# A change to a kernel

A Trainium2 kernel in raw Bass. Each change is traced through the code before it is run; then its result is given, and at the end why.

## The inputs

From the reference program:

~~~python
kernel_name = 'mk_gnn_ffn_d1_gnn_r8_83c27e'
~~~

The reference program's inputs, by name, type and shape:

~~~text
x: float32 [6250, 512]
src: int32 [100000]
dst: int32 [100000]
edge_weight: float32 [100000]
L0_gnn_Wl: float32 [3, 512, 512]
L0_gnn_Wr: float32 [3, 512, 512]
L0_gnn_b: float32 [3, 512]
L0_ffn_W1: float32 [512, 512]
L0_ffn_b1: float32 [512]
L0_ffn_W2: float32 [512, 512]
L0_ffn_b2: float32 [512]
~~~

## The kernel

This version passes the check below. Lines that stand in the diff are not repeated here, as marked.

~~~python
from contextlib import ExitStack
import concourse.bass as bass
from concourse import mybir
P = 128
NODES = 6250
EDGES = 100000
D = 512
KT = D // P
LAYERS = 3
TILES = -(-NODES // P)
ROWS = TILES * P
CPG = 4
GROUPS = -(-EDGES // (P * CPG))
# ... lines 14 to 20 stand in the diff
EPS = 1e-5
assert GROUPS % 2 == 0 and TILES % BATCH == 0 and BATCHES % 2 == 1 and PAIRS <= P
ALU = mybir.AluOpType
ACT = mybir.ActivationFunctionType
AXX = mybir.AxisListType.X
F32 = mybir.dt.float32
F32R = mybir.dt.float32r
# ... lines 28 to 33 stand in the diff
        def sb(name, shape, dt=F32):
            return ctx.enter_context(nc.sbuf_tensor(name, shape, dt))
        def psum(name, shape):
            return ctx.enter_context(nc.psum_tensor(name, shape, F32))
        def sem(name):
            return ctx.enter_context(nc.semaphore(name))
        z = [nc.dram_tensor(f"z{i}", (ROWS, D), F32).ap() for i in range(LAYERS + 1)]
        table_dram = nc.dram_tensor("table_dram", (2, GROUPS), F32).ap()
        z_tiles = [zi.rearrange("(t p) d -> t p d", p=P) for zi in z]
        z_batches = z[0].rearrange("(g t p) d -> g p t d", t=BATCH, p=P)
# ... lines 44 to 50 stand in the diff
        idx = sb("idx", [P, 2, CPG], I32)
        rows = sb("rows", [P, 2 * CPG, D])
        msg_hi = sb("msg_hi", [P, 2 * CPG, D], F32R)
        msg_lo = sb("msg_lo", [P, 2 * CPG, D], F32R)
        onehot = sb("onehot", [P, 2, CPG, P], F32R)
        wl = sb("wl", [P, KT, D])
        wr = sb("wr", [P, KT, D])
        bias = sb("bias", [1, D])
# ... lines 59 to 90 stand in the diff
        meanT_ps = psum("meanT_ps", [P, KT, P])
        zT_ps = psum("zT_ps", [P, KT, P])
        dense_ps = psum("dense_ps", [P, D])
        hid_ps = psum("hid_ps", [P, KT, P])
        s_xin = [sem(f"s_xin{i}") for i in range(2)]
        s_z0 = [sem(f"s_z0{i}") for i in range(2)]
        s_norm = sem("s_norm")
        s_var = sem("s_var")
        s_rstd = sem("s_rstd")
        s_stat = sem("s_stat")
        s_cleared = sem("s_cleared")
        s_edges = sem("s_edges")
        s_consts = sem("s_consts")
        s_vconst = sem("s_vconst")
        s_reach = sem("s_reach")
        s_tab = sem("s_tab")
        s_tab_dma = sem("s_tab_dma")
        s_ffn_w = sem("s_ffn_w")
        s_mask = sem("s_mask")
        s_table = sem("s_table")
        s_idx = sem("s_idx")
        s_rows = [sem(f"s_rows{i}") for i in range(2 * CPG)]
        s_hi = sem("s_hi")
        s_lo = sem("s_lo")
        s_onehot = sem("s_onehot")
        s_visit = sem("s_visit")
# ... lines 117 to 122 stand in the diff
        s_zT_ps = sem("s_zT_ps")
        s_zT = sem("s_zT")
        s_meanT_ps = sem("s_meanT_ps")
        s_meanT = sem("s_meanT")
        s_dense = sem("s_dense")
        s_zout = sem("s_zout")
        s_zstored = sem("s_zstored")
        s_fxz = [sem(f"s_fxz{i}") for i in range(2)]
        s_fstat = sem("s_fstat")
        s_res = sem("s_res")
        s_fn = sem("s_fn")
        s_fT_ps = sem("s_fT_ps")
        s_fT = sem("s_fT")
        s_hid_ps = sem("s_hid_ps")
        s_hid = sem("s_hid")
        s_y = sem("s_y")
        s_reset = sem("s_reset")
        s_sum = sem("s_sum")
        s_out = [sem(f"s_out{i}") for i in range(2)]
        s_passed = {e: sem(f"s_passed_{e}") for e in ("sp", "pool", "pe", "dve")}
# ... lines 143 to 148 stand in the diff
        fsum = [rows[:, 6 + i, :] for i in range(2)]
        def tile_of(tiles, t):
            return tiles[bass.ds(t, 1)].rearrange("a p d -> (a p) d")
        def table(eng, tab, i, lo, hi):
            return eng.value_load(tab[0:1, bass.ds(i, 1)], min_val=lo, max_val=hi)
        def first_tile(eng, g):
            return table(eng, first_i, g, 0, LAST_TILE)
        def end_tile(eng, g):
            return table(eng, end_i, g + 1, 1, TILES)
        def last_tile_before(eng, g):
            return table(eng, end_i, g, 1, TILES) - 1
        def settled_range(eng, p):
# ... lines 161 to 168 stand in the diff
            sp.dma_start(src_cols[:], src).then_inc(s_edges, 16)
            sp.dma_start(dst_i[:], dst).then_inc(s_edges, 16)
            sp.dma_start(w_cols[:], weight).then_inc(s_edges, 16)
            for g in range(2, BATCHES):
                sp.wait_ge(s_norm, BATCH * (g - 1))
                load_batch(g, g % 2)
            sp.wait_ge(s_tab, 5)
            for i in range(2):
                sp.dma_start(table_dram[i].rearrange("(p two) -> p two", two=2), reach[0:PAIRS, i, :]).then_inc(s_tab_dma, 16)
            sp.wait_ge(s_tab_dma, 32)
            for i in range(2):
                sp.dma_start(lo_hi[0:1, i, :], table_dram[i:i + 1, :]).then_inc(s_tab_dma, 16)
            for kt in range(KT):
# ... lines 182 to 212 stand in the diff
                    sp.wait_ge(s_res, 2 * u + i + 1)
                    load_ffn(2 * u + i + 2, i)
                    store_ffn(2 * u + i, i)
            for t in range(TILES - 3, TILES):
                if t + 2 < TILES:
# ... lines 218 to 237 stand in the diff
                if g >= 2:
# ... lines 239 to 253 stand in the diff
                        for k in range(CPG):
                            slot = par * CPG + k
                            chunk = layer * CHUNKS + p * (2 * CPG) + slot
                            pool.wait_ge(s_lo, chunk + 1)
                            pool.sem_inc(s_passed["pool"])
                            nc.gpsimd.indirect_dma_start(
                                out=rows[:, slot, :], out_offset=None, in_=z[layer],
                                in_offset=bass.IndirectOffsetOnAxis(ap=idx[:, par, k:k + 1], axis=0),
                            ).then_inc(s_rows[slot], 16)
            with pool.Fori(0, TILES) as t:
                pool.wait_ge(s_var, t + BATCHES + 1)
                nc.gpsimd.tensor_tensor(rstd[:, 0:1], veps[:, 0:1], half[:, 0:1], ALU.pow).then_inc(s_rstd, 1)
        @block.scalar
# ... lines 267 to 273 stand in the diff
                store_z0(g, g % 2)
            act.wait_ge(s_z0[0], 16 * (BATCHES // 2 + 1))
            act.wait_ge(s_z0[1], 16 * (BATCHES // 2))
            act.wait_ge(s_vconst, 5)
            act.wait_ge(s_edges, 48)
# ... lines 279 to 293 stand in the diff
                with act.Fori(0, PAIRS) as p:
                    for par in range(2):
                        group = layer * GROUPS + 2 * p + par
                        act.wait_ge(s_group, group + 1)
                        for k in range(CPG):
                            slot = par * CPG + k
                            act.wait_ge(s_rows[slot], 16 * (layer * PAIRS + p + 1))
# ... lines 301 to 321 stand in the diff
                                         bias=b1_cols[:, m:m + 1]).then_inc(s_hid, 1)
            copy_fT(0)
            with act.Fori(0, LAST_TILE) as t:
                gelu(t)
                copy_fT(t + 1)
            gelu(LAST_TILE)
        @block.tensor
# ... lines 329 to 408 stand in the diff
                        last = nc.tensor.matmul(hid_ps[:, m, :], w1[:, at:at + P], zT[:, kt, :],
# ... lines 410 to 418 stand in the diff
                last.then_inc(s_y, 1)
            transposes(0)
            with pe.Fori(0, LAST_TILE) as t:
                first_products(t)
                transposes(t + 1)
                second_products(t)
            first_products(LAST_TILE)
            second_products(LAST_TILE)
# ... lines 427 to 437 stand in the diff
                ins.then_inc(s_tab, 1)
                dve.wait_ge(s_tab, chain[0])
            dve.wait_ge(s_reach, 16)
            link(nc.vector.tensor_reduce(reach[0:PAIRS, 0, :], reach_src, AXX, ALU.min))
            link(nc.vector.tensor_reduce(reach[0:PAIRS, 1, :], reach_src, AXX, ALU.max))
            link(nc.vector.tensor_copy(reach_i[0:PAIRS], reach[0:PAIRS]))
            link(nc.vector.tensor_scalar(reach_i[0:PAIRS], reach_i[0:PAIRS], 7, None, ALU.arith_shift_right))
            link(nc.vector.tensor_copy(reach[0:PAIRS], reach_i[0:PAIRS]))
            dve.wait_ge(s_edges, 48)
            nc.vector.tensor_copy(dst_cols[:], dst_i).then_inc(s_vconst, 1)
            dve.wait_ge(s_vconst, 5)
# ... lines 449 to 455 stand in the diff
                dve.wait_ge(s_stat, BATCH * (2 * g + 2))
# ... lines 457 to 463 stand in the diff
            link(nc.vector.tensor_copy(first_i[:], lo_hi[:, 0, :]))
            link(nc.vector.memset(end_i[:, 0:1], 1))
            link(nc.vector.tensor_scalar(lo_hi[:, 1, :], lo_hi[:, 1, :], 1.0, None, ALU.add))
            link(nc.vector.tensor_copy(end_i[:, 1:GROUPS + 1], lo_hi[:, 1, :]))
            link(nc.vector.tensor_reduce(least[:, 0, :], lo_hi[:, 0, :].rearrange("a (p two) -> a p two", two=2),
                                         AXX, ALU.min))
            step, side = 1, 0
            while step < PAIRS:
                a, z = least[:, side, :], least[:, 1 - side, :]
                link(nc.vector.tensor_tensor(z[:, 0:PAIRS - step], a[:, 0:PAIRS - step], a[:, step:PAIRS], ALU.min))
                link(nc.vector.tensor_copy(z[:, PAIRS - step:PAIRS], a[:, PAIRS - step:PAIRS]))
                step, side = 2 * step, 1 - side
            link(nc.vector.memset(settled[:, 0:2], 0))
            nc.vector.tensor_copy(settled[:, 2:PAIRS + 1], least[:, side, 1:PAIRS]).then_inc(s_table, 1)
            dve.wait_ge(s_table, 1)
# ... lines 479 to 561 stand in the diff
                nc.vector.bn_stats(stats[:, 0, :], res[i]).then_inc(s_fstat, 1)
                dve.wait_ge(s_fstat, 2 * t + 1)
                dve.sem_inc(s_passed["dve"])
# ... lines 565 to 577 stand in the diff
                norm(u, 1)
                add_residual(u, 0)
                norm(u + 1, 0)
                add_residual(u, 1)
            add_residual(TILES // 2, 0)
def kernel(x, src, dst, edge_weight, L0_gnn_Wl, L0_gnn_Wr, L0_gnn_b, L0_ffn_W1, L0_ffn_b1, L0_ffn_W2, L0_ffn_b2):
    import numpy as np
    import concourse.bacc as bacc
    from concourse.bass_utils import run_bass_kernel_spmd
    def columns(a, width, fill):
        a = np.asarray(a)
        return np.ascontiguousarray(np.pad(a, (0, width * P - EDGES), constant_values=fill).reshape(width, P).T)
    nodes = np.pad(np.asarray(x), ((0, ROWS - NODES), (0, 0)))
    arrays = {
        "x": nodes,
        "src": columns(src, IDX_COLS, 0),
        "dst": columns(dst, CHUNKS, -1),
        "dst_groups": np.pad(np.asarray(dst), (0, CHUNKS * P - EDGES), mode="edge").reshape(PAIRS, 2, CPG * P),
        "edge_weight": columns(edge_weight, CHUNKS, 0),
        "Wl": np.asarray(L0_gnn_Wl),
        "Wr": np.asarray(L0_gnn_Wr),
        "b": np.asarray(L0_gnn_b),
        "W1T": np.ascontiguousarray(np.asarray(L0_ffn_W1).T),
        "b1": np.ascontiguousarray(np.asarray(L0_ffn_b1).reshape(KT, P).T),
        "W2T": np.ascontiguousarray(np.asarray(L0_ffn_W2).T),
        "b2": np.asarray(L0_ffn_b2).reshape(1, D),
    }
    nc = bacc.Bacc("TRN2", target_bir_lowering=False, num_devices=1)
    args = [nc.dram_tensor(f"in_{name}", a.shape, mybir.dt.from_np(a.dtype), kind="ExternalInput").ap()
            for name, a in arrays.items()]
    result = nc.dram_tensor("out_0", (ROWS, D), F32, kind="ExternalOutput").ap()
    gnn_ffn_kernel(nc, *args, result)
    ran = run_bass_kernel_spmd(nc, [{f"in_{name}": a for name, a in arrays.items()}], core_ids=[0])
    return ran.results[0]["out_0"][:NODES]
~~~

## The check

Each version is built for the chip and then run in the instruction-level simulator with its race detector on. The run must end, and the outputs must be finite and agree with the reference within bounds. A version can fail by a data race, a semaphore race, a deadlock, NaN or inf, wrong values, a read of memory that it has not written, or a refusal by the build. The simulator fills memory that was never written with NaN and refuses most reads of bytes that still belong to an earlier tile.

## Change 1, to the kernel above

~~~diff
--- before.py
+++ after.py
@@ -14,7 +14,6 @@
 PAIRS = GROUPS // 2
 CHUNKS = GROUPS * CPG
 IDX_COLS = CHUNKS + 2 * CPG
-AGG = D + 2
 BATCH = 7
 BATCHES = TILES // BATCH
 LAST_TILE = TILES - 1
@@ -28,6 +27,8 @@
 I32 = mybir.dt.int32
 def tril_cols(kt):
     return D - kt * P
+def done(n):
+    return n + 1
 TRIL = [sum(tril_cols(j) for j in range(kt)) for kt in range(KT + 1)]
 def gnn_ffn_kernel(nc, x, src, dst, dst_groups, weight, Wl, Wr, b, W1T, b1, W2T, b2, out):
     with ExitStack() as ctx:
@@ -44,7 +45,10 @@
         x_batches = x.rearrange("(g t p) d -> g p t d", t=BATCH, p=P)
         x_tiles = x.rearrange("(t p) d -> t p d", p=P)
         out_tiles = out.rearrange("(t p) d -> t p d", p=P)
-        agg = sb("agg", [P, TILES, AGG])
+        agg = sb("agg", [P, TILES, D])
+        degree = sb("degree", [P, TILES, 2])
+        deg_tmp = sb("deg_tmp", [P, 2])
+        rdegree = sb("rdegree", [P, TILES])
         src_cols = sb("src_cols", [P, IDX_COLS], I32)
         dst_cols = sb("dst_cols", [P, CHUNKS])
         w_cols = sb("w_cols", [P, CHUNKS])
@@ -59,32 +63,28 @@
         w1 = sb("w1", [P, TRIL[KT]])
         w2 = sb("w2", [P, TRIL[KT]])
         b1_cols = sb("b1_cols", [P, KT])
-        b2_row = sb("b2_row", [1, D])
         zrow = sb("zrow", [P, D])
         mean = sb("mean", [P, D])
         meanT = sb("meanT", [P, KT, P])
         zT = sb("zT", [P, KT, P])
         zout = sb("zout", [P, D])
         ident = sb("ident", [P, P])
-        iota_i = sb("iota_i", [P, P], I32)
         iota = sb("iota", [P, P])
-        tile_i = sb("tile_i", [P, TILES], I32)
         tile_base = sb("tile_base", [P, TILES])
         ones_f = sb("ones_f", [P, P])
-        ones_r = sb("ones_r", [P, 2], F32R)
+        ones_r = sb("ones_r", [P, P], F32R)
+        bias_hi = sb("bias_hi", [1, D], F32R)
+        bias_lo = sb("bias_lo", [1, D], F32R)
         zero = sb("zero", [P, 1])
         half = sb("half", [P, BATCH])
         stats = sb("stats", [P, BATCH, 6])
         moments = sb("moments", [P, BATCH, 2])
         veps = sb("veps", [P, BATCH])
         rstd = sb("rstd", [P, BATCH])
-        degree = sb("degree", [P, 2])
         reach = sb("reach", [P, 2, 2])
         reach_i = sb("reach_i", [P, 2, 2], I32)
-        lo_hi = sb("lo_hi", [1, 2, GROUPS])
         first_i = sb("first_i", [1, GROUPS], I32)
         end_i = sb("end_i", [1, GROUPS + 1], I32)
-        least = sb("least", [1, 2, PAIRS])
         settled = sb("settled", [1, PAIRS + 1], I32)
         visit_ps = [psum(f"visit_ps{i}", [P, D]) for i in range(2)]
         deg_ps = [psum(f"deg_ps{i}", [P, D]) for i in range(2)]
@@ -117,6 +117,7 @@
         s_added = sem("s_added")
         s_group = sem("s_group")
         s_weights = sem("s_weights")
+        s_bias = sem("s_bias")
         s_zrow = sem("s_zrow")
         s_mean = sem("s_mean")
         s_deg = sem("s_deg")
@@ -143,6 +144,10 @@
         block = ctx.enter_context(nc.Block())
         reach_src = rows[0:PAIRS, 0:2, :].bitcast(I32)
         dst_i = rows[:, 2:4, :].rearrange("p a d -> p (a d)").bitcast(I32)[:, 0:CHUNKS]
+        lo_hi = rows[0:1, 4, 0:2 * GROUPS].rearrange("a (i g) -> a i g", i=2)
+        least = rows[0:1, 5, 0:2 * PAIRS].rearrange("a (i p) -> a i p", i=2)
+        iota_i = rows[:, 6, 0:P].bitcast(I32)
+        tile_i = rows[:, 7, 0:TILES].bitcast(I32)
         fx = [rows[:, i, :] for i in range(2)]
         fz = [rows[:, 2 + i, :] for i in range(2)]
         res = [rows[:, 4 + i, :] for i in range(2)]
@@ -161,8 +166,11 @@
             return table(eng, settled, p, 0, LAST_TILE), table(eng, settled, p + 1, 0, LAST_TILE)
         @block.sync
         def _(sp):
+            sp.sem_inc(s_zstored, 16)
+            for i in range(2):
+                sp.sem_inc(s_out[i], 16)
             def load_batch(g, parity):
-                sp.dma_start(agg[:, bass.ds(g * BATCH, BATCH), 0:D], x_batches[g]).then_inc(s_xin[parity], 16)
+                sp.dma_start(agg[:, g * BATCH:(g + 1) * BATCH, :], x_batches[g]).then_inc(s_xin[parity], 16)
             load_batch(0, 0)
             load_batch(1, 1)
             sp.dma_start(reach_src[:], dst_groups).then_inc(s_reach, 16)
@@ -182,31 +190,37 @@
                 for w, dram in ((w1, W1T), (w2, W2T)):
                     sp.dma_start(w[:, TRIL[kt]:TRIL[kt + 1]], dram[kt * P:(kt + 1) * P, kt * P:D]).then_inc(s_ffn_w, 16)
             sp.dma_start(b1_cols[:], b1).then_inc(s_ffn_w, 16)
-            sp.dma_start(b2_row[:], b2).then_inc(s_ffn_w, 16)
             for layer in range(LAYERS):
-                sp.wait_ge(s_dense, layer * TILES)
+                sp.wait_ge(s_dense, done(layer * TILES))
                 for kt in range(KT):
                     sp.dma_start(wl[:, kt, :], Wl[layer, kt * P:(kt + 1) * P, :]).then_inc(s_weights, 16)
                     sp.dma_start(wr[:, kt, :], Wr[layer, kt * P:(kt + 1) * P, :]).then_inc(s_weights, 16)
+                sp.wait_ge(s_bias, 2 * layer)
                 sp.dma_start(bias[:], b[layer:layer + 1, :]).then_inc(s_weights, 16)
                 sp.wait_ge(s_z0[0], 16 * (BATCHES // 2 + 1))
                 sp.wait_ge(s_z0[1], 16 * (BATCHES // 2))
-                sp.wait_ge(s_zstored, 16 * TILES * layer)
-                sp.sem_inc(s_passed["sp"])
-                with sp.Fori(0, TILES) as t:
-                    q = layer * TILES + t
-                    sp.wait_ge(s_zT_ps, q)
+                sp.wait_ge(s_zstored, 16 * done(layer * TILES))
+                def load_z(t):
+                    sp.wait_ge(s_zT_ps, done(layer * TILES + t))
                     sp.dma_start(zrow[:], tile_of(z_tiles[layer], t)).then_inc(s_zrow, 16)
-                    sp.wait_ge(s_zout, q + 1)
+                def store_z(t):
+                    sp.wait_ge(s_zout, done(layer * TILES + t + 1))
                     sp.dma_start(tile_of(z_tiles[layer + 1], t), zout[:]).then_inc(s_zstored, 16)
-            sp.wait_ge(s_zstored, 16 * TILES * LAYERS)
+                load_z(0)
+                with sp.Fori(0, LAST_TILE) as t:
+                    load_z(t + 1)
+                    store_z(t)
+                store_z(LAST_TILE)
+            sp.wait_ge(s_bias, 2 * LAYERS)
+            sp.dma_start(bias[:], b2).then_inc(s_weights, 16)
+            sp.wait_ge(s_zstored, 16 * done(TILES * LAYERS))
             def load_ffn(t, i):
                 sp.dma_start(fx[i], tile_of(x_tiles, t)).then_inc(s_fxz[i], 16)
                 sp.dma_start(fz[i], tile_of(z_tiles[LAYERS], t)).then_inc(s_fxz[i], 16)
             load_ffn(0, 0)
             load_ffn(1, 1)
             def store_ffn(t, i):
-                sp.wait_ge(s_sum, t + 1)
+                sp.wait_ge(s_sum, done(t + 1))
                 sp.dma_start(tile_of(out_tiles, t), fsum[i]).then_inc(s_out[i], 16)
             with sp.Fori(0, TILES // 2 - 1) as u:
                 for i in range(2):
@@ -218,20 +232,21 @@
                     sp.wait_ge(s_res, t + 1)
                     load_ffn(t + 2, t % 2)
                 store_ffn(t, t % 2)
-            sp.wait_ge(s_out[0], 16 * (TILES // 2 + 1))
-            sp.wait_ge(s_out[1], 16 * (TILES // 2))
+            sp.wait_ge(s_out[0], 16 * done(TILES // 2 + 1))
+            sp.wait_ge(s_out[1], 16 * done(TILES // 2))
         @block.gpsimd
         def _(pool):
-            nc.gpsimd.iota(iota_i[:], pattern=[[1, P]], base=0, channel_multiplier=0).then_inc(s_consts, 1)
-            nc.gpsimd.iota(tile_i[:], pattern=[[P, TILES]], base=0, channel_multiplier=0).then_inc(s_consts, 1)
+            nc.gpsimd.iota(iota_i, pattern=[[1, P]], base=0, channel_multiplier=0).then_inc(s_consts, 1)
+            nc.gpsimd.iota(tile_i, pattern=[[P, TILES]], base=0, channel_multiplier=0).then_inc(s_consts, 1)
             nc.gpsimd.memset(half[:], -0.5).then_inc(s_consts, 1)
+            nc.gpsimd.memset(degree[:], 0.0).then_inc(s_consts, 1)
             nc.gpsimd.memset(ones_f[:], 1.0).then_inc(s_consts, 1)
-            pool.wait_ge(s_consts, 4)
+            pool.wait_ge(s_consts, 5)
             nc.gpsimd.affine_select(out=ident[:], in_=ones_f[:], compare_op=ALU.is_equal, fill=0.0, base=0,
                                     pattern=[[-1, P]], channel_multiplier=1).then_inc(s_consts, 1)
             def clear(g, parity, turn):
                 pool.wait_ge(s_z0[parity], 16 * (turn + 1))
-                nc.gpsimd.memset(agg[:, bass.ds(g * BATCH, BATCH), :], 0.0).then_inc(s_cleared, 1)
+                nc.gpsimd.memset(agg[:, g * BATCH:(g + 1) * BATCH, :], 0.0).then_inc(s_cleared, 1)
             for g in range(BATCHES):
                 pool.wait_ge(s_var, g + 1)
                 nc.gpsimd.tensor_tensor(rstd[:], veps[:], half[:], ALU.pow).then_inc(s_rstd, 1)
@@ -239,15 +254,14 @@
                     clear(g - 2, g % 2, (g - 2) // 2)
             for g in range(BATCHES - 2, BATCHES):
                 clear(g, g % 2, g // 2)
-            pool.wait_ge(s_ffn_w, 16 * (2 * KT + 2))
+            pool.wait_ge(s_ffn_w, 16 * (2 * KT + 1))
             for kt in range(KT):
                 for w in (w1, w2):
                     diag = w[:, TRIL[kt]:TRIL[kt] + P]
                     nc.gpsimd.affine_select(out=diag, in_=diag, compare_op=ALU.is_ge, fill=0.0, base=0,
                                             pattern=[[1, P]], channel_multiplier=-1).then_inc(s_mask, 1)
             for layer in range(LAYERS):
-                pool.wait_ge(s_zstored, 16 * TILES * layer)
-                pool.sem_inc(s_passed["pool"])
+                pool.wait_ge(s_zstored, 16 * done(TILES * layer))
                 with pool.Fori(0, PAIRS) as p:
                     for par in range(2):
                         pool.wait_ge(s_idx, layer * (GROUPS + 2) + 2 * p + par + 1)
@@ -267,7 +281,7 @@
         def _(act):
             def store_z0(g, parity):
                 act.wait_ge(s_norm, BATCH * (g + 1))
-                act.dma_start(z_batches[g], agg[:, bass.ds(g * BATCH, BATCH), 0:D]).then_inc(s_z0[parity], 16)
+                act.dma_start(z_batches[g], agg[:, g * BATCH:(g + 1) * BATCH, :]).then_inc(s_z0[parity], 16)
             for g in range(BATCHES):
                 if g >= 2:
                     act.wait_ge(s_z0[g % 2], 16 * (g // 2))
@@ -279,15 +293,25 @@
             act.wait_ge(s_table, 1)
             def write_idx(g, par):
                 nc.scalar.copy(idx[:, par, :], src_cols[:, bass.ds(g * CPG, CPG)]).then_inc(s_idx, 1)
-            def dense_tile(q):
-                act.wait_ge(s_zT_ps, q + 1)
-                act.wait_ge(s_dense, q)
+            def copy_transposes(q):
+                act.wait_ge(s_zT_ps, done(q + 1))
+                act.wait_ge(s_dense, done(q))
                 nc.scalar.copy(zT[:], zT_ps[:]).then_inc(s_zT, 1)
-                act.wait_ge(s_meanT_ps, q + 1)
+                act.wait_ge(s_meanT_ps, done(q + 1))
                 nc.scalar.copy(meanT[:], meanT_ps[:]).then_inc(s_meanT, 1)
-                act.wait_ge(s_dense, q + 1)
-                act.wait_ge(s_zstored, 16 * q)
+            def relu(q):
+                act.wait_ge(s_dense, done(q + 1))
+                act.wait_ge(s_zstored, 16 * done(q))
                 nc.scalar.activation(zout[:], dense_ps[:], ACT.Relu).then_inc(s_zout, 1)
+            def dense_tile(layer, t):
+                q = layer * TILES + t
+                with act.If(t > 0):
+                    relu(q - 1)
+                with act.Else():
+                    pass
+                copy_transposes(q)
+            for s in (s_zT, s_meanT, s_zout, s_fT, s_hid):
+                act.sem_inc(s)
             for layer in range(LAYERS):
                 write_idx(0, 0)
                 write_idx(1, 1)
@@ -301,21 +325,21 @@
                             nc.scalar.activation(msg_hi[:, slot, :], rows[:, slot, :], ACT.Copy,
                                                  scale=w_cols[:, bass.ds(p * (2 * CPG) + slot, 1)]).then_inc(s_hi, 1)
                         write_idx(2 * p + par + 2, par)
-                        if par == 0:
-                            first, end = settled_range(act, p)
-                            with act.If(first < end):
-                                with act.Fori(first, end) as t:
-                                    dense_tile(layer * TILES + t)
-                            with act.Else():
-                                pass
+                    first, end = settled_range(act, p)
+                    with act.If(first < end):
+                        with act.Fori(first, end) as t:
+                            dense_tile(layer, t)
+                    with act.Else():
+                        pass
                 first = table(act, settled, PAIRS, 0, LAST_TILE)
                 with act.Fori(first, TILES) as t:
-                    dense_tile(layer * TILES + t)
+                    dense_tile(layer, t)
+                relu(layer * TILES + LAST_TILE)
             def copy_fT(t):
-                act.wait_ge(s_fT_ps, t + 1)
+                act.wait_ge(s_fT_ps, done(t + 1))
                 nc.scalar.copy(zT[:], zT_ps[:]).then_inc(s_fT, 1)
             def gelu(t):
-                act.wait_ge(s_y, t)
+                act.wait_ge(s_y, done(t))
                 act.wait_ge(s_hid_ps, t + 1)
                 for m in range(KT):
                     nc.scalar.activation(meanT[:, m, :], hid_ps[:, m, :], ACT.Gelu,
@@ -329,80 +353,102 @@
         def _(pe):
             pe.wait_ge(s_table, 1)
             pe.wait_ge(s_vconst, 5)
-            pe.wait_ge(s_consts, 5)
+            pe.wait_ge(s_consts, 6)
             visits = pe.alloc_register("pe_visits")
             before = pe.alloc_register("pe_before")
+            emptied = pe.alloc_register("pe_emptied")
             pe.reg_mov(visits, 0)
-            pe.reg_mov(before, 0)
-            def visit(par):
+            pe.reg_mov(before, done(0))
+            for s in (s_zT_ps, s_meanT_ps, s_dense, s_fT_ps, s_y):
+                pe.sem_inc(s)
+            def visit(par, with_degrees, group_ends):
                 pe.reg_add(visits, visits, 1)
                 pe.wait_ge(s_onehot, visits)
+                if with_degrees:
+                    for k in range(CPG):
+                        nc.tensor.matmul(deg_ps[par][:, 0:2], onehot[:, par, k, :], ones_r[:, 0:2],
+                                         start=(k == 0), stop=(k == CPG - 1))
                 for k in range(CPG):
-                    slot = par * CPG + k
-                    nc.tensor.matmul(visit_ps[par][:], onehot[:, par, k, :], msg_hi[:, slot, :],
-                                     start=(k == 0), stop=False)
-                    nc.tensor.matmul(visit_ps[par][:], onehot[:, par, k, :], msg_lo[:, slot, :],
-                                     start=False, stop=(k == CPG - 1))
-                    last = nc.tensor.matmul(deg_ps[par][:, 0:2], onehot[:, par, k, :], ones_r[:],
-                                            start=(k == 0), stop=(k == CPG - 1))
+                    last = nc.tensor.matmul(visit_ps[par][:], onehot[:, par, k, :], msg_hi[:, par * CPG + k, :],
+                                            start=(k == 0), stop=False)
+                if group_ends:
+                    last.then_inc(s_group, 1)
+                for k in range(CPG):
+                    last = nc.tensor.matmul(visit_ps[par][:], onehot[:, par, k, :], msg_lo[:, par * CPG + k, :],
+                                            start=False, stop=(k == CPG - 1))
                 last.then_inc(s_visit, 1)
-            def dense_tile(q):
-                pe.wait_ge(s_zT, q)
+            def transposes(q):
+                pe.wait_ge(s_zT, done(q))
                 pe.wait_ge(s_zrow, 16 * (q + 1))
                 for kt in range(KT):
                     last = nc.tensor.transpose(zT_ps[:, kt, :], zrow[:, kt * P:(kt + 1) * P], ident[:])
                 last.then_inc(s_zT_ps, 1)
-                pe.wait_ge(s_meanT, q)
+                pe.wait_ge(s_meanT, done(q))
                 pe.wait_ge(s_mean, q + 1)
                 for kt in range(KT):
                     last = nc.tensor.transpose(meanT_ps[:, kt, :], mean[:, kt * P:(kt + 1) * P], ident[:])
                 last.then_inc(s_meanT_ps, 1)
-                pe.wait_ge(s_zout, q)
-                nc.tensor.matmul(dense_ps[:], ones_f[0:1, :], bias[:], start=True, stop=False)
-                pe.wait_ge(s_zT, q + 1)
+            def products(q):
+                pe.wait_ge(s_zout, done(q))
+                for part in (bias_hi, bias_lo):
+                    nc.tensor.matmul(dense_ps[:], ones_r[0:1, :], part[:], start=(part is bias_hi), stop=False)
+                pe.wait_ge(s_zT, done(q + 1))
                 for kt in range(KT):
                     nc.tensor.matmul(dense_ps[:], zT[:, kt, :], wr[:, kt, :], start=False, stop=False)
-                pe.wait_ge(s_meanT, q + 1)
+                pe.wait_ge(s_meanT, done(q + 1))
                 for kt in range(KT):
                     last = nc.tensor.matmul(dense_ps[:], meanT[:, kt, :], wl[:, kt, :], start=False, stop=(kt == KT - 1))
                 last.then_inc(s_dense, 1)
             for layer in range(LAYERS):
                 pe.wait_ge(s_weights, 16 * (2 * KT + 1) * (layer + 1))
-                pe.sem_inc(s_passed["pe"])
+                pe.wait_ge(s_bias, 2 * (layer + 1))
                 with pe.Fori(0, PAIRS) as p:
                     for par in range(2):
                         group = layer * GROUPS + 2 * p + par
                         first, end = first_tile(pe, 2 * p + par), end_tile(pe, 2 * p + par)
                         pe.wait_ge(s_lo, (group + 3) * CPG)
                         pe.wait_ge(s_added, before)
-                        pe.reg_mov(before, visits)
-                        visit(par)
+                        pe.reg_add(before, visits, done(0))
                         with pe.If(first + 1 < end):
                             with pe.Fori(first + 1, end):
-                                pe.wait_ge(s_added, visits)
-                                visit(par)
+                                visit(par, layer == 0, False)
+                                pe.reg_add(emptied, visits, done(0))
+                                pe.wait_ge(s_added, emptied)
                         with pe.Else():
                             pass
+                        visit(par, layer == 0, True)
                         if par == 0:
                             first, end = settled_range(pe, p)
                             with pe.If(first < end):
-                                with pe.Fori(first, end) as t:
-                                    dense_tile(layer * TILES + t)
+                                with pe.If(first + 1 < end):
+                                    with pe.Fori(first, end - 1) as t:
+                                        transposes(layer * TILES + t)
+                                        products(layer * TILES + t)
+                                with pe.Else():
+                                    pass
+                                transposes(layer * TILES + end - 1)
+                            with pe.Else():
+                                pass
+                        else:
+                            with pe.If(first < end):
+                                products(layer * TILES + end - 1)
                             with pe.Else():
                                 pass
                 first = table(pe, settled, PAIRS, 0, LAST_TILE)
                 with pe.Fori(first, TILES) as t:
-                    dense_tile(layer * TILES + t)
+                    transposes(layer * TILES + t)
+                    products(layer * TILES + t)
             pe.wait_ge(s_mask, 2 * KT)
+            pe.wait_ge(s_bias, 2 * (LAYERS + 1))
             def transposes(t):
-                pe.wait_ge(s_fT, t)
+                pe.wait_ge(s_fT, done(t))
                 pe.wait_ge(s_fn, t + 1)
                 for kt in range(KT):
                     last = nc.tensor.transpose(zT_ps[:, kt, :], mean[:, kt * P:(kt + 1) * P], ident[:])
                 last.then_inc(s_fT_ps, 1)
             def first_products(t):
-                pe.wait_ge(s_hid, KT * t)
-                pe.wait_ge(s_fT, t + 1)
+                pe.wait_ge(s_hid, done(KT * t))
+                pe.wait_ge(s_fT, done(t + 1))
                 for m in range(KT):
                     for kt in range(m + 1):
                         at = TRIL[kt] + (m - kt) * P
@@ -410,9 +456,10 @@
                                                 start=(kt == 0), stop=(kt == m))
                 last.then_inc(s_hid_ps, 1)
             def second_products(t):
-                pe.wait_ge(s_sum, t)
-                nc.tensor.matmul(dense_ps[:], ones_f[0:1, :], b2_row[:], start=True, stop=False)
-                pe.wait_ge(s_hid, KT * (t + 1))
+                pe.wait_ge(s_sum, done(t))
+                for part in (bias_hi, bias_lo):
+                    nc.tensor.matmul(dense_ps[:], ones_r[0:1, :], part[:], start=(part is bias_hi), stop=False)
+                pe.wait_ge(s_hid, done(KT * (t + 1)))
                 for kt in range(KT):
                     last = nc.tensor.matmul(dense_ps[:, kt * P:D], meanT[:, kt, :], w2[:, TRIL[kt]:TRIL[kt + 1]],
                                             start=False, stop=(kt == KT - 1))
@@ -427,11 +474,11 @@
         @block.vector
         def _(dve):
             dve.wait_ge(s_consts, 2)
-            nc.vector.tensor_copy(iota[:], iota_i[:]).then_inc(s_vconst, 1)
-            nc.vector.tensor_copy(tile_base[:], tile_i[:]).then_inc(s_vconst, 1)
+            nc.vector.tensor_copy(iota[:], iota_i).then_inc(s_vconst, 1)
+            nc.vector.tensor_copy(tile_base[:], tile_i).then_inc(s_vconst, 1)
             nc.vector.memset(zero[:], 0.0).then_inc(s_vconst, 1)
-            dve.wait_ge(s_consts, 4)
-            nc.vector.tensor_copy(ones_r[:], ones_f[:, 0:2]).then_inc(s_vconst, 1)
+            dve.wait_ge(s_consts, 5)
+            nc.vector.tensor_copy(ones_r[:], ones_f[:]).then_inc(s_vconst, 1)
             chain = [0]
             def link(ins):
                 chain[0] += 1
@@ -449,7 +496,7 @@
             for g in range(BATCHES):
                 dve.wait_ge(s_xin[g % 2], 16 * (g // 2 + 1))
                 for j in range(BATCH):
-                    nc.vector.bn_stats(stats[:, j, :], agg[:, g * BATCH + j, 0:D]).then_inc(s_stat, 1)
+                    nc.vector.bn_stats(stats[:, j, :], agg[:, g * BATCH + j, :]).then_inc(s_stat, 1)
                 dve.wait_ge(s_stat, BATCH * (2 * g + 1))
                 for j in range(BATCH):
                     nc.vector.bn_aggr(moments[:, j, :], stats[:, j, :]).then_inc(s_stat, 1)
@@ -457,7 +504,7 @@
                 nc.vector.tensor_scalar(veps[:], moments[:, :, 1], EPS, None, ALU.add).then_inc(s_var, 1)
                 dve.wait_ge(s_rstd, g + 1)
                 for j in range(BATCH):
-                    row = agg[:, g * BATCH + j, 0:D]
+                    row = agg[:, g * BATCH + j, :]
                     nc.vector.tensor_scalar(row, row, moments[:, j, 0:1], rstd[:, j:j + 1],
                                             ALU.subtract, ALU.mult).then_inc(s_norm, 1)
             dve.wait_ge(s_tab_dma, 64)
@@ -479,83 +526,107 @@
             dve.wait_ge(s_cleared, BATCHES)
             dve.sem_inc(s_lo, 2 * CPG)
             dve.sem_inc(s_group, 2)
+            dve.sem_inc(s_added, 1)
+            dve.sem_inc(s_sum, 1)
             asked = dve.alloc_register("visits_asked")
             added = dve.alloc_register("visits_added")
             dve.reg_mov(asked, 0)
-            dve.reg_mov(added, 0)
+            dve.reg_mov(added, done(0))
+            def split_bias(row, n):
+                nc.vector.tensor_copy(bias_hi[:], row[:]).then_inc(s_bias, 1)
+                dve.wait_ge(s_bias, 2 * n + 1)
+                nc.vector.tensor_tensor(bias_lo[:], row[:], bias_hi[:].bitcast(F32), ALU.subtract).then_inc(s_bias, 1)
+            def low_parts(layer, p, par):
+                for k in range(CPG):
+                    slot = par * CPG + k
+                    chunk = p * (2 * CPG) + slot
+                    dve.wait_ge(s_hi, layer * CHUNKS + chunk + 1)
+                    nc.vector.scalar_tensor_tensor(
+                        out=msg_lo[:, slot, :], in0=rows[:, slot, :], scalar=w_cols[:, bass.ds(chunk, 1)],
+                        in1=msg_hi[:, slot, :].bitcast(F32), op0=ALU.mult, op1=ALU.subtract).then_inc(s_lo, 1)
             def match(t, p, par):
-                for k in range(CPG):
-                    last = nc.vector.tensor_scalar(onehot[:, par, k, :], iota[:], tile_base[:, bass.ds(t, 1)],
-                                                   dst_cols[:, bass.ds(p * (2 * CPG) + par * CPG + k, 1)],
-                                                   ALU.add, ALU.is_equal)
-                last.then_inc(s_onehot, 1)
+                dst4 = dst_cols[:, bass.ds(p * (2 * CPG) + par * CPG, CPG)].rearrange("p (k a) -> p k a", a=1)
+                nc.vector.scalar_tensor_tensor(
+                    out=onehot[:, par], in0=iota[:].rearrange("p (a c) -> p a c", a=1).broadcast_to([P, CPG, P]),
+                    scalar=tile_base[:, bass.ds(t, 1)], in1=dst4.broadcast_to([P, CPG, P]),
+                    op0=ALU.add, op1=ALU.is_equal).then_inc(s_onehot, 1)
                 dve.reg_add(asked, asked, 1)
-            def tile_agg(t, lo, hi):
-                return agg[:, bass.ds(t, 1), lo:hi].rearrange("p a d -> p (a d)")
-            def add_visit(t, par, group_ends):
+            def tile_of_agg(t):
+                return agg[:, bass.ds(t, 1), :].rearrange("p a d -> p (a d)")
+            def add_visit(t, par, with_degrees):
                 dve.wait_ge(s_added, added)
+                dve.wait_ge(s_visit, added)
                 dve.reg_add(added, added, 1)
-                dve.wait_ge(s_visit, added)
-                ins = nc.vector.tensor_tensor(tile_agg(t, 0, D), tile_agg(t, 0, D), visit_ps[par][:], ALU.add)
-                if group_ends:
-                    ins.then_inc(s_group, 1)
-                nc.vector.tensor_tensor(tile_agg(t, D, AGG), tile_agg(t, D, AGG), deg_ps[par][:, 0:2],
-                                        ALU.add).then_inc(s_added, 1)
-            def mean_tile(t, q):
+                if with_degrees:
+                    d = degree[:, bass.ds(t, 1), :].rearrange("p a d -> p (a d)")
+                    nc.vector.tensor_tensor(d, d, deg_ps[par][:, 0:2], ALU.add)
+                nc.vector.tensor_tensor(tile_of_agg(t), tile_of_agg(t), visit_ps[par][:], ALU.add).then_inc(s_added, 1)
+            def mean_tile(layer, t):
+                q = layer * TILES + t
                 dve.wait_ge(s_added, added)
-                nc.vector.tensor_scalar(degree[:, 0:1], tile_agg(t, D, D + 1), 1.0, None, ALU.max).then_inc(s_deg, 1)
-                dve.wait_ge(s_deg, 2 * q + 1)
-                nc.vector.reciprocal(degree[:, 1:2], degree[:, 0:1]).then_inc(s_deg, 1)
-                dve.wait_ge(s_deg, 2 * q + 2)
-                dve.wait_ge(s_meanT_ps, q)
-                nc.vector.tensor_scalar(mean[:], tile_agg(t, 0, D), degree[:, 1:2], None, ALU.mult).then_inc(s_mean, 1)
-                dve.wait_ge(s_mean, q + 1)
-                nc.vector.tensor_scalar(tile_agg(t, 0, AGG), zero[:].broadcast_to([P, AGG]), 0.0, None,
-                                        ALU.add).then_inc(s_reset, 1)
+                rd = rdegree[:, bass.ds(t, 1)]
+                if layer == 0:
+                    nc.vector.tensor_scalar(deg_tmp[:, 0:1], degree[:, bass.ds(t, 1), 0:1].rearrange("p a d -> p (a d)"),
+                                            1.0, None, ALU.max).then_inc(s_deg, 1)
+                    dve.wait_ge(s_deg, 3 * t + 1)
+                    nc.vector.reciprocal(deg_tmp[:, 1:2], deg_tmp[:, 0:1]).then_inc(s_deg, 1)
+                    dve.wait_ge(s_deg, 3 * t + 2)
+                    nc.vector.tensor_scalar(rd, deg_tmp[:, 1:2], 1.0, None, ALU.mult).then_inc(s_deg, 1)
+                    dve.wait_ge(s_deg, 3 * t + 3)
+                dve.wait_ge(s_meanT_ps, done(q))
+                nc.vector.tensor_scalar(mean[:], tile_of_agg(t), rd, None, ALU.mult).then_inc(s_mean, 1)
+                if layer < LAYERS - 1:
+                    dve.wait_ge(s_mean, q + 1)
+                    nc.vector.tensor_scalar(tile_of_agg(t), zero[:].broadcast_to([P, D]), 0.0, None,
+                                            ALU.add).then_inc(s_reset, 1)
             for layer in range(LAYERS):
-                dve.wait_ge(s_reset, layer * TILES)
-                dve.sem_inc(s_passed["dve"])
+                if layer:
+                    dve.wait_ge(s_reset, layer * TILES)
+                    dve.wait_ge(s_dense, done(layer * TILES))
+                dve.wait_ge(s_weights, 16 * (2 * KT + 1) * (layer + 1))
+                split_bias(bias, layer)
+                low_parts(layer, 0, 0)
                 with dve.Fori(0, PAIRS) as p:
                     for par in range(2):
                         first, end = first_tile(dve, 2 * p + par), end_tile(dve, 2 * p + par)
-                        for k in range(CPG):
-                            slot = par * CPG + k
-                            chunk = p * (2 * CPG) + slot
-                            dve.wait_ge(s_hi, layer * CHUNKS + chunk + 1)
-                            nc.vector.scalar_tensor_tensor(
-                                out=msg_lo[:, slot, :], in0=rows[:, slot, :], scalar=w_cols[:, bass.ds(chunk, 1)],
-                                in1=msg_hi[:, slot, :].bitcast(F32), op0=ALU.mult, op1=ALU.subtract).then_inc(s_lo, 1)
                         match(first, p, par)
                         before = last_tile_before(dve, 2 * p + par)
                         if par == 1:
-                            add_visit(before, 0, True)
+                            add_visit(before, 0, layer == 0)
+                            with dve.If(p < PAIRS - 1):
+                                low_parts(layer, (p + 1).with_bounds(min_val=1, max_val=PAIRS - 1), 0)
+                            with dve.Else():
+                                pass
                         else:
                             with dve.If(p > 0):
-                                add_visit(before, 1, True)
+                                add_visit(before, 1, layer == 0)
                             with dve.Else():
                                 pass
+                            settled_first, settled_end = settled_range(dve, p)
+                            with dve.If(settled_first < settled_end):
+                                with dve.Fori(settled_first, settled_end) as t:
+                                    mean_tile(layer, t)
+                            with dve.Else():
+                                pass
+                            low_parts(layer, p, 1)
                         with dve.If(first + 1 < end):
                             with dve.Fori(first + 1, end) as t:
                                 dve.wait_ge(s_visit, asked)
                                 match(t, p, par)
-                                add_visit(t - 1, par, False)
+                                add_visit(t - 1, par, layer == 0)
                         with dve.Else():
                             pass
-                        if par == 0:
-                            first, end = settled_range(dve, p)
-                            with dve.If(first < end):
-                                with dve.Fori(first, end) as t:
-                                    mean_tile(t, layer * TILES + t)
-                            with dve.Else():
-                                pass
-                add_visit(last_tile_before(dve, GROUPS), 1, True)
+                add_visit(last_tile_before(dve, GROUPS), 1, layer == 0)
                 first = table(dve, settled, PAIRS, 0, LAST_TILE)
                 with dve.Fori(first, TILES) as t:
-                    mean_tile(t, layer * TILES + t)
+                    mean_tile(layer, t)
+            dve.wait_ge(s_dense, done(LAYERS * TILES))
+            dve.wait_ge(s_weights, 16 * ((2 * KT + 1) * LAYERS + 1))
+            split_bias(bias, LAYERS)
             def norm(u, i):
                 t = 2 * u + i
                 if not isinstance(u, int):
-                    dve.wait_ge(s_sum, t - 1)
+                    dve.wait_ge(s_sum, done(t - 1))
                 dve.wait_ge(s_fxz[i], 32 * (u + 1))
                 nc.vector.tensor_tensor(res[i], fx[i], fz[i], ALU.add).then_inc(s_res, 1)
                 dve.wait_ge(s_res, t + 1)
@@ -565,13 +636,13 @@
                 nc.vector.bn_aggr(moments[:, 0, :], stats[:, 0, :]).then_inc(s_fstat, 1)
                 dve.wait_ge(s_fstat, 2 * t + 2)
                 nc.vector.tensor_scalar(veps[:, 0:1], moments[:, 0, 1:2], EPS, None, ALU.add).then_inc(s_var, 1)
-                dve.wait_ge(s_fT_ps, t)
+                dve.wait_ge(s_fT_ps, done(t))
                 dve.wait_ge(s_rstd, t + BATCHES + 1)
                 nc.vector.tensor_scalar(mean[:], res[i], moments[:, 0, 0:1], rstd[:, 0:1],
                                         ALU.subtract, ALU.mult).then_inc(s_fn, 1)
             def add_residual(u, i):
-                dve.wait_ge(s_out[i], 16 * u)
-                dve.wait_ge(s_y, 2 * u + i + 1)
+                dve.wait_ge(s_out[i], 16 * done(u))
+                dve.wait_ge(s_y, done(2 * u + i + 1))
                 nc.vector.tensor_tensor(fsum[i], res[i], dense_ps[:], ALU.add).then_inc(s_sum, 1)
             norm(0, 0)
             with dve.Fori(0, TILES // 2) as u:
~~~

### Trace

1. Hunks in order.
- Constants: AGG goes; `done(n)` returns n + 1.
- SBUF: `agg` shrinks to [P, TILES, D]; `degree` grows to [P, TILES, 2]; `deg_tmp`, `rdegree`, `bias_hi`, `bias_lo` arrive; `ones_r` widens to [P, P]; `b2_row` goes; `iota_i`, `tile_i`, `lo_hi`, `least` become views of `rows` slots 6, 7, 4 and 5.
- Semaphores: `s_bias` is new; many start one count (or 16) higher.
- sync: `load_z(t + 1)` moves before `store_z(t)`; `bias` is reused for b2.
- gpsimd: a `degree` memset; counts move to 5 and 6.
- scalar: relu of tile q - 1 moves into the dense tile q; dense tiles run after both parities.
- tensor: degrees only in layer 0; `s_group` from the hi matmuls; transposes at par 0, the last tile's products at par 1.
- vector: one-instruction `match`, `low_parts` ahead of use, `mean_tile` before the visit loop, split bias, FFN counts.

2. Sizes. NODES 6250 gives TILES 49 and BATCHES 7; EDGES 100000 gives GROUPS 196, PAIRS 98, CHUNKS 784. `lo_hi` takes 392 of 512 elements of slot 4 and `least` 196 of slot 5. Added bytes per partition are 392 + 8 + 196 + 504 + 4096 = 5196; removed are 392 + 2048 + 512 + 196 + 1568 + 784 + 8 = 5508. Space falls.

3. Can a gather overwrite the scratch views too early? Gathers wait for `s_idx`, written after `act.wait_ge(s_table, 1)` and `act.wait_ge(s_vconst, 5)`. The last reader of `least` increments `s_table`, and the readers of `iota_i` and `tile_i` increment `s_vconst`. Those two scalar waits close it.

4. Constants. Pool increments `s_consts` for iota, iota, half, degree, ones_f, which is 5, and ident makes 6. Vector waits 5, tensor waits 6. `degree` is therefore zero before the first `tensor_tensor(d, d, ...)`.

5. Raised counts. `s_zT` starts at 1; `transposes(q)` waits q + 1, so q copies have completed. `s_out[0]` starts at 16 and receives 25 stores, ending at 416 = 16 * done(25). `s_hid` starts at 1 and PE waits 4t + 1 and 4t + 5. `s_added` starts at 1; the first `add_visit` waits `s_added` 1 and `s_visit` 1, the second 2 and 2. The Trainium skill's DMA page asks that a DMA semaphore be 0 at first DMA use, while `sp.sem_inc(s_zstored, 16)` and the `s_out` increments precede DMAs. The counts stay consistent, because only one store per semaphore is outstanding at each wait; whether the simulator objects is not printed.

6. Bias. In layer 0 `s_weights` reaches 144, vector writes `bias_hi` (`s_bias` 1) and `bias_lo` (2), and PE waits 2. For b2, sync waits 6, vector waits 16 * 28 = 448, and PE waits 8. Rewriting `bias_hi` in a later layer is held by `dve.wait_ge(s_dense, done(layer * TILES))`. The operands are F32R on one partition, both starting at partition 0.

7. Visits. A group with three tiles makes two visits in the loop, each followed by `pe.wait_ge(s_added, emptied)`, then the final one. Bank `visit_ps[par]` is rewritten only after its addition. `before` covers all visits up to group g - 2, the previous user of that bank.

8. Does `low_parts(p + 1, 0)` overwrite `msg_lo` while PE reads it for group 2p? `add_visit(before, 0, ...)` just ahead waits `s_visit` for that group's last visit. For par 1, `add_visit(before, 1, ...)` does the same. `msg_hi` is freed by `s_group` after the last hi matmul, and PE had already waited `s_lo`, so the vector's read is past as well.

9. `match` in one instruction: in0 [P, 4, 128] from iota with a zero step, in1 the four dst columns repeated, output `onehot[:, par]` of the same shape. It computes (iota + base) == dst, as before.

10. Does `mean_tile` ahead of the visit loop block? With one settled tile q it waits `s_meanT_ps >= done(q)`, met by transposes of q - 1 in an earlier pair. With two settled tiles in one pair, and group 2p spanning tiles, the second mean waits for a transpose that PE issues after visits that need the vector loop. That would be a cycle, but it depends on the unseen destinations; about 2041 edges per tile against 1024 per pair make it unlikely for even degrees.

11. Split transposes and products on PE. At the top of each parity stands `first, end = first_tile(pe, 2 * p + par), end_tile(pe, 2 * p + par)`. At par 0, after the visit, `first, end = settled_range(pe, p)` rebinds the names. The Python loop then takes par = 1 and its top line rebinds them again, to the tile range of group 2p + 1. The else branch, `with pe.If(first < end): products(layer * TILES + end - 1)`, therefore does not test the settled range. Is there another assignment between? The hunk is printed without a gap there; none.

12. First trip, layer 0, p = 0, par = 1. `end_tile` is the last tile of group 1 plus one, so at least 1 and above `first`; the branch is always taken. With sorted destinations first = 0, end = 1, and `products(0)` is issued. It waits `s_zout >= 1`, met by the scalar engine's initial increment, runs two bias matmuls, then reaches `pe.wait_ge(s_zT, done(q + 1))`, which is 2.

13. Who brings `s_zT` to 2? Only `nc.scalar.copy(zT[:], zT_ps[:])` in `copy_transposes(0)`, after `act.wait_ge(s_zT_ps, done(q + 1))`, also 2. `s_zT_ps` stands at 1 and rises only by PE's `transposes(0)`. At p = 0 the settled range is empty, since `memset(settled[:, 0:2], 0)` makes both entries 0, so the par 0 branch issued no transposes. The next `transposes` stands behind the blocked wait in PE's own stream. PE waits for scalar, and scalar can only wait for PE.

14. Do other destinations escape? If they are unsorted, end may be 49 and `products(48)` waits `s_zout >= 49`, while `s_zout` is 1 and no relu can run before a product. Any end from 1 to 49 blocks at p = 0. Vector and scalar go on for a short way, then stop: vector needs the visits of group 2, and scalar needs `s_group` or `s_rows` counts that depend on them.

15. Remaining places, briefly. Sync's `load_z(t + 1)` before `store_z(t)` needs only the transposes of t and closes. FFN ordering of `dense_ps` runs through relu, store, load, norm and `s_fn`. The FFN is not reached, nor is any race seen before the block.

16. Weighing. The hang in steps 11 to 14 is certain on every schedule and comes in the first pair of layer 0. The cycle of step 10 depends on data and lies later; the nonzero DMA semaphore start of step 5 is only a possible refusal. The forecast is a deadlock on PE's wait for `s_zT`.

Verdict before the run: it deadlocks (chance of passing: 3 in 100).

### Result

The version deadlocked.

~~~text
DeadlockException: Deadlock detected!
simulate(): machine quiescent with 37 timeline(s) still parked — deadlock:
  Core 0: PE waits for ACT, ACT waits for PE.
  The program has branches, so an instruction said to be still to come may never run.
  Core 0: PE is stuck at I-1487 (Matmult, kernel.py:397): s_zT (Sem139) is 1 and must be >= 2. ACT I-727 (TensorCopy, kernel.py:299) would add 1, but comes 41 instructions after I-3897, where ACT is stuck; 5 more instructions would add to it.
  Core 0: ACT is stuck at I-3897 (FusedRegOp
~~~

## Trying a fix

Steps 11 to 13 found it: PE's Matmult sits on s_zT (Sem139) at 1, needing 2, while ACT's TensorCopy waits behind PE. The text breaks off at ACT's FusedRegOp. The par 1 branch must test the settled range of p; reloading it there supplies that.

~~~diff
--- before.py
+++ after.py
@@ -431,4 +431,5 @@
                                 pass
                         else:
+                            first, end = settled_range(pe, p)
                             with pe.If(first < end):
                                 products(layer * TILES + end - 1)
~~~

Both parities now read the same settled entries for p, so each products call at par 1 follows its own transposes and an empty range issues neither. Two more register loads per pair add a small risk in the build. The data-dependent cycle of step 10 stays but needs two tiles settling in one pair, against about 2041 edges per tile. A race beyond the first pair could have been hidden by the hang. Chance of passing: 86 in 100.

The patched version passed the check.

The run confirms that reloading the settled range at par 1 ends the deadlock, with no race or wrong value behind it; the patched version was not run on a chip. It cures the fault: `products` again follows the transposes of its own tile, no wait is added, and the split over the parities stays. Keeping the pair of par 0 under names of its own would make the par 1 branch test the same range. Step 10's order is untouched.

## Why change 1 failed

The deciding rule comes from the code: a Python name read in a branch holds its latest assignment, and a branch moved to a later trip of an unrolled loop reads whatever that trip assigned. Before the change the whole `dense_tile` ran at par 0, right after `settled_range(pe, p)` was read, so no assignment came between. A chip would hang too, by the same semaphore cycle (not run).

The trace in hindsight. Steps 11 to 13 decided it, and they hold. Step 12 drew its numbers for sorted destinations; the needed value 2 confirms end = 1. Step 14 named `s_group` or `s_rows` for scalar; "ACT waits for PE" favours `s_group`, which PE has likely brought only to 4 where group 4 needs 5. Step 5's doubt about raised DMA semaphores is settled for the simulator only: the patched version keeps `sp.sem_inc(s_zstored, 16)`. Step 10's cycle needs two settled tiles in one pair and a group 2p that spans tiles; only its likelihood rested on a guess about the degrees. The patched version has the same order and passed, so the cycle is not met with these inputs, yet remains possible for others.

To carry over. When a change splits work so that its second half runs in a later trip of an unrolled Python loop, check each name that half reads against every assignment made in between, then count the semaphore for a trip in which the first half issued nothing.
